# A change to a kernel

A Trainium2 kernel in raw Bass. Each change is traced through the code before it is run; then its result is given, and at the end why.

## The inputs

The reference program's inputs, by name, type and shape:

~~~text
x: float32 [6250, 128]
src: int32 [106250]
dst: int32 [106250]
edge_weight: float32 [106250]
L0_gnn_W1: float32 [257, 128]
L0_gnn_b1: float32 [128]
L0_gnn_W2: float32 [128, 128]
L0_gnn_b2: float32 [128]
L0_gnn_U1: float32 [256, 128]
L0_gnn_c1: float32 [128]
L0_gnn_U2: float32 [128, 128]
L0_gnn_c2: float32 [128]
L1_gnn_factors: float32 [6250, 128]
L1_gnn_Wm: float32 [256, 128]
L1_gnn_bm: float32 [128]
L1_gnn_Wc: float32 [256, 128]
L1_gnn_bc: float32 [128]
L2_gnn_W: float32 [4, 128, 32]
L2_gnn_a_l: float32 [4, 32]
L2_gnn_a_r: float32 [4, 32]
L3_gnn_W_in: float32 [2, 128, 128]
L3_gnn_W_out: float32 [2, 128, 128]
~~~

## The kernel

This version passes the check below. Parts that the changes do not touch are left out, as marked.

~~~python
from contextlib import ExitStack
import concourse.bass as bass
from concourse import mybir
P = 128
E = 106250
N = 6250
F = 128
HEADS = 4
HID = F // HEADS
EB = 512
CT = EB // P
NB = -(-E // EB)
NB += -NB % CT
EP = NB * EB
T = EP // P
TC = -(-T // P)
TL = T - (TC - 1) * P
NG = -(-N // EB)
NT = NG * CT
NP = NT * P
SLOTS = 4
STRETCH = 8
# ... lines 23 to 31 left out
def steps(eng, n, unroll, *pieces):
    last = max(lag for lag, _ in pieces)
    head = -(-(last + unroll) // unroll) * unroll
    main = max(head, n - n % unroll)
    def alone(i):
        for lag, f in pieces:
            if 0 <= i - lag < n:
                f((i - lag) // unroll, (i - lag) % unroll)
    for i in range(min(head, n + last)):
        alone(i)
    if main > head:
        with eng.Fori(head // unroll, main // unroll) as r:
            for u in range(unroll):
                for lag, f in pieces:
                    d = u - lag
                    f(r + d // unroll if d // unroll else r, d % unroll)
    for i in range(main, n + last):
        alone(i)
def gnn_program(nc, a, out):
# ... lines 51 to 55 left out
    def sem(name):
        return ctx.enter_context(nc.semaphore(name))
    def dram(name, shape, dt=F32):
        return nc.dram_tensor(name, shape, dt, kind="Internal").ap()
    with ctx:
        meta_d = dram("edge_meta", [4, EP], BF16)
        weight_d = dram("edge_weight_padded", [1, EP])
        dst_d = dram("dst_rows", [T, P])
        last_dst_d = dram("tile_last_dst", [1, T])
        start_d = dram("row_start", [1, NP + P])
        first_d = dram("receiver_rows", [EP, F])
        recv_d = dram("receiver_table", [NP, F])
        send_d = dram("sender_table", [NP, F])
        factor_d = dram("factor_table", [NP, F])
# ... lines 70 to 72 left out
        ident = sb("ident", [P, P])
# ... lines 74 to 86 left out
        wm = sb("wm", [P, 2, F]); bm = sb("bm", [P, 1]); wc = sb("wc", [P, 2, F]); bc = sb("bc", [P, 1])
# ... lines 88 to 90 left out
        gath_all = sb("gath", [P, 2 * STRETCH, CT, F + HEADS])
        gath = [gath_all[:, s, :, :] for s in range(2 * STRETCH)]
        recv = [sb(f"recv{s}", [P, CT, F]) for s in range(SLOTS)]
        meta = [sb(f"meta{s}", [P, 3, EB], BF16) for s in range(SLOTS)]
        rows = [sb(f"rows{s}", [P, CT, F + HEADS]) for s in range(SLOTS)]
        same = [sb(f"same{s}", [P, CT, P]) for s in range(2)]
        hid = [sb(f"hid{s}", [P, EB]) for s in range(2)]
# ... lines 98 to 114 left out
        bank = [ps(f"bank{k}") for k in range(8)]
        agg, aggT, y_nm, prod = recv[0:2], scan, recv[2:4], [sb(f"prod{s}", [P, EB]) for s in range(2)]
        xT_new, recv_o, firsts = den, same, gath
        v_done = sem("v_done")
        a_done = sem("a_done")
# ... lines 120 to 173 left out
        t_em = sem("t_em"); t_last = sem("t_last"); t_carry = sem("t_carry"); t_dlast = sem("t_dlast"); t_dcarry = sem("t_dcarry")
        t_sum = sem("t_sum"); t_weighted = sem("t_weighted")
        t_scoreT = sem("t_scoreT"); t_lastT = sem("t_lastT"); t_carryT = sem("t_carryT"); t_dlastT = sem("t_dlastT")
        t_dcarryT = sem("t_dcarryT")
        t_sumT = sem("t_sumT")
# ... lines 179 to 184 stand in the diff
            used = {"gath": 0, "x": 0}
            def carve(where, shape, dt=F32):
                n = shape[0] * (shape[1] if len(shape) > 1 else 1)
                words = n if dt != BF16 else n // 2
                flat = gath_all[:, :, :, :].rearrange("p s c f -> p (s c f)") if where == "gath" else x_nm[:, :, :].rearrange("p t f -> p (t f)")
                t = flat[:, used[where]:used[where] + words]
                used[where] += words
                t = t if dt == F32 else t.bitcast(dt)
                return t.rearrange("p (a b) -> p a b", b=shape[1]) if len(shape) > 1 else t
            dst_r, src_r = carve("x", [TC, P], I32), carve("x", [TC, P], I32)
            prev_r = psb("prev_r", [P, TC], I32)
            prev_f = psb("prev_f", [P, TC])
# ... lines 197 to 203 stand in the diff
            tail = psb("tail", [1, P])
            tiles = psb("tiles", [P, NT])
            tiles_i = psb("tiles_i", [P, NT], I32)
            inside = psb("inside", [P, NT])
            start_f = psb("start_f", [P, NT])
            end_f = psb("end_f", [P, NT])
            lone = psb("lone", [P, NT])
            start_t = psb("start_t", [NT, P])
            end_t = psb("end_t", [NT, P])
            found = xT[:, :].rearrange("p (t k) -> p t k", k=P)
            filled = sem("prep_filled"); zeroed = sem("prep_zeroed"); zero_ready = sem("prep_zero_ready")
            loaded = sem("prep_loaded"); ident_done = sem("ident_done")
            marked = sem("prep_marked"); written = sem("prep_written"); turned = sem("prep_turned")
            rows_f_ready = sem("prep_rows_f_ready"); p_done = sem("p_done"); turn_free = sem("prep_turn_free")
# ... lines 218 to 224 stand in the diff
            with nc.Block() as block:
                @block.sync
                def _(sp):
                    sp.wait_ge(filled, 3)
                    sp.sem_inc(filled, -3)
                    for r, t in ((dst_r, a["dst"]), (src_r, a["src"])):
                        sp.dma_start(r[:, 0:TC - 1, :], t[0:full * P].rearrange("(c p k) -> p c k", p=P, k=P)).then_inc(loaded, 16)
                        sp.dma_start(r[0:rest, TC - 1, :], t[full * P:(full + rest) * P].rearrange("(p k) -> p k", k=P)).then_inc(loaded, 16)
                        sp.dma_start(r[rest:rest + 1, TC - 1, 0:left], t[E - left:E].rearrange("(p k) -> p k", p=1)).then_inc(loaded, 16)
                    with nc.allow_non_contiguous_dma("one word of each tile"):
                        for c in range(TC):
                            lo, n = (1, P - 1) if c == 0 else (0, P if c < TC - 1 else rest + 1)
# ... lines 237 to 242 stand in the diff
                                   (w2[:, :], a["L0_gnn_W2"]), (b2[:, :], a["L0_gnn_b2"].partition_broadcast(P)),
# ... lines 244 to 250 stand in the diff
                                   (wh[:, :, :], a["L2_gnn_W"].rearrange("k f h -> f k h")),
                                   (al[:, :], a["L2_gnn_a_l"].rearrange("k h -> (k h)").partition_broadcast(P)),
                                   (ar[:, :], a["L2_gnn_a_r"].rearrange("k h -> (k h)").partition_broadcast(P)),
# ... lines 254 to 275 stand in the diff
                    sp.dma_start(start_d[0:1, NP:NP + P], tail[:, :]).then_inc(start_written, 16)
                    sp.wait_ge(start_written, 32)
                    sp.sem_inc(start_written, -32)
# ... lines 279 to 286 stand in the diff
                                    (t_er_free, 1), (t_cb_free, 1), (t_gath_free, 2 * STRETCH)):
                        sp.sem_inc(free, n)
                @block.scalar
# ... lines 290 to 300 stand in the diff
                    pool.memset(src_r[:, TC - 1, :], 0).then_inc(filled, 1)
                    pool.memset(prev_r[:, 1:TC], N).then_inc(p_done, 1)
                    pool.memset(prev_r[:, 0:1], -1).then_inc(p_done, 1)
                    pool.memset(ident[:, :], 0.0).then_inc(p_done, 1)
                    pool.memset(eps[:, :], LN_EPS).then_inc(p_done, 1)
                    pool.memset(over_head[:, :], 0.0).then_inc(p_done, 1)
                    pool.memset(tail[:, :], float(EP)).then_inc(p_done, 1)
                    pool.iota(node_i[:, :], pattern=[[P, NT]], base=0, channel_multiplier=1).then_inc(p_done, 1)
# ... lines 309 to 311 left out
                    pool.affine_select(out=ident[:, :], in_=ident[:, :], compare_op=ALU.not_equal, fill=1.0, base=0,
                                       pattern=[[-1, P]], channel_multiplier=1).then_inc(ident_done, 1)
                    pool.affine_select(out=over_head[:, :], in_=over_head[:, :], compare_op=ALU.not_equal, fill=1.0, base=0,
# ... lines 315 to 317 left out
                    for t in range(NT):
                        pool.indirect_dma_start(out=found[:, t, :], out_offset=None, in_=dst_d[:, :],
                                                in_offset=bass.IndirectOffsetOnAxis(ap=tiles_i[:, t:t + 1], axis=0),
                                                bounds_check=T - 1, oob_is_err=False).then_inc(found_in, 16)
                @block.vector
                def _(v):
                    def chain(ins):
# ... lines 325 to 337 stand in the diff
                    v.tensor_copy(first_dst[:, :], dst_r[:, :, 0]).then_inc(v_done, 1)
# ... lines 339 to 344 stand in the diff
                    v.sem_inc(v_done, -2)
                    chain(v.tensor_scalar(bar[:, :, :], goes[:, :, :], -1.0, BIG, ALU.add, ALU.mult))
                    chain(v.tensor_scalar(begins[:, :, :], goes[:, :, :], -1.0, 1.0, ALU.mult, ALU.add))
                    chain(v.memset(begins[:, :, 0:1], 0.0))
                    for c in range(TC):
                        v.tensor_tensor_scan(rank_f[:, c, :], begins[:, c, :], begins[:, c, :], 0.0, ALU.add, ALU.max).then_inc(v_done, 1)
                    v.wait_ge(v_done, TC)
                    v.sem_inc(v_done, -TC)
                    chain(v.tensor_copy(rank_b[:, :, :], rank_f[:, :, :]))
                    chain(v.tensor_scalar(begins[:, :, :], rank_f[:, :, :], 0.0, None, ALU.is_equal))
                    chain(v.tensor_tensor(begins[:, :, :], begins[:, :, :], goes[:, :, 0:1].to_broadcast([P, TC, P]), ALU.mult))
                    chain(v.tensor_scalar(first_b[:, :, :], begins[:, :, :], -1.0, BIG, ALU.add, ALU.mult))
# ... lines 357 to 359 left out
                    for c in range(TC):
                        n = P if c < TC - 1 else TL
                        v.wait_ge(turned, 1)
                        v.sem_inc(turned, -1)
                        v.tensor_copy(src_cols[:, c * P:c * P + n], bank[c % 2][:, 0:n])
                        v.tensor_copy(rank_cols[:, c * P:c * P + n], bank[c % 2][:, P:P + n]).then_inc(turn_free, 1)
                    v.wait_ge(ident_done, 2)
                    ones_at = over_head[:, :].rearrange("p (t h d) -> p t h d", h=HEADS, d=HID)[:, :, :, 0]
                    chain(v.reduce_sum(tile_of[:, :], ones_at, mybir.AxisListType.X))
                    chain(v.reduce_sum(head_of[:, :], ones_at.rearrange("p t h -> p h t"), mybir.AxisListType.X))
                    v.sem_inc(heads_ready, 1)
                    v.wait_ge(turned, 1)
                    v.sem_inc(turned, -1)
                    chain(v.tensor_copy(head_ofT[:, :], bank[4][0:HEADS, 0:P]))
                    v.wait_ge(lasts_in, 16)
# ... lines 375 to 382 stand in the diff
                    v.wait_ge(found_in, 16 * NT)
# ... lines 384 to 391 stand in the diff
                    v.sem_inc(turned, -1)
                    chain(v.tensor_copy(start_t[:, :], bank[2][0:NT, 0:P]))
                    v.sem_inc(start_out, 1)
                    v.wait_ge(turned, 1)
                    v.sem_inc(turned, -1)
                    chain(v.tensor_copy(end_f[:, :], bank[3][:, 0:NT]))
# ... lines 398 to 402 left out
                    chain(v.tensor_scalar(end_f[:, :], end_f[:, :], -1.0, 0.0, ALU.add, ALU.max))
                    chain(v.tensor_copy(end_i[:, :], end_f[:, :]))
                    chain(v.tensor_scalar(lone[:, :], mask[:, :], -FAR, FAR, ALU.mult, ALU.add))
                    chain(v.tensor_tensor(lone[:, :], lone[:, :], start_f[:, :], ALU.add))
                    chain(v.tensor_copy(start_i[:, :], lone[:, :]))
                @block.tensor
                def _(pe):
# ... lines 410 to 412 left out
                    for c in range(TC):
                        if c >= 2:
                            pe.wait_ge(turn_free, 1)
                            pe.sem_inc(turn_free, -1)
                        pe.transpose(bank[c % 2][:, 0:P], src_f[:, c, :], ident[:, :])
                        pe.transpose(bank[c % 2][:, P:2 * P], rank_f[:, c, :], ident[:, :]).then_inc(turned, 1)
# ... lines 419 to 424 stand in the diff
                    pe.wait_ge(end_in, 16)
                    pe.sem_inc(end_in, -16)
                    pe.transpose(bank[3][:, 0:NT], end_t[:, :], ident[0:NT, 0:NT]).then_inc(turned, 1)
# ... lines 428 to 436 stand in the diff
            norm = k in (1, 2, 3, 5)
            turn = k in (0, 1, 2, 3, 6)
            makes_recv = k in (0, 1, 2)
            by_matmul = k in (0, 1, 2, 6)
            wx, wa = {1: (u1[:, 0, :], u1[:, 1, :]), 2: (wc[:, 0, :], wc[:, 1, :]), 4: (w_in[:, 0, :], w_in[:, 1, :]),
                      5: (w_out[:, 0, :], w_out[:, 1, :])}.get(k, (None, None))
            back = u2 if k == 1 else ident
            w_tab = {0: w1[:, 0, :], 2: wh[:, :, :].rearrange("p k h -> p (k h)"), 6: wm[:, 1, :]}.get(k)
            w_recv = {0: w1[:, 1, :], 1: wm[:, 0, :]}.get(k)
            width = F + HEADS if k == 3 else F
            from_d = att_scan_d if k == 3 else scan_d
            to_d = {0: send_d, 2: att_d, 3: send_d, 4: send_d, 6: factor_d}.get(k)
            to_w = F + HEADS if k == 2 else F
            agg_ps, hid_ps, rows_ps, x_ps, tab_ps = bank[0:2], bank[2:4], bank[4:6], bank[6], bank[7]
# ... lines 451 to 453 left out
            groups = [(NG + 1 - s) // 2 for s in range(2)]
            with nc.Block() as block:
                @block.gpsimd
                def _(pool):
                    def gather(q, s):
                        pool.wait_ge(n_gath_free, 1)
                        pool.sem_inc(n_gath_free, -1)
                        pool.tensor_copy(idx[s][:, :], end_i[:, part(q, s, 2, CT)]).then_inc(n_idx, 1)
                        pool.wait_ge(n_idx, 1)
                        pool.sem_inc(n_idx, -1)
                        for c in range(CT):
                            pool.indirect_dma_start(out=gath[s][:, c, 0:width], out_offset=None, in_=from_d[:, :],
                                                    in_offset=bass.IndirectOffsetOnAxis(ap=idx[s][:, c:c + 1], axis=0),
                                                    bounds_check=EP - 1, oob_is_err=False).then_inc(node_got[s], 16)
                    def scatter(q, s):
                        pool.wait_ge(n_recv_sc, 1)
                        pool.sem_inc(n_recv_sc, -1)
                        pool.tensor_copy(idx[2 + s][:, :], start_i[:, part(q, s, 2, CT)]).then_inc(n_idx, 1)
                        pool.wait_ge(n_idx, 1)
                        pool.sem_inc(n_idx, -1)
                        for c in range(CT):
                            pool.indirect_dma_start(out=first_d[:, :],
                                                    out_offset=bass.IndirectOffsetOnAxis(ap=idx[2 + s][:, c:c + 1], axis=0),
                                                    in_=recv_o[s][:, c, :], in_offset=None,
                                                    bounds_check=EP - 1, oob_is_err=False).then_inc(scattered[s], 16)
                    work = [(0, gather)] * gathers + [(7 if gathers else 0, scatter)] * makes_recv
                    if work:
                        steps(pool, NG, 2, *work)
                    if makes_recv:
                        pool.wait_ge(n_recv_all, 1)
                        pool.sem_inc(n_recv_all, -1)
                        for c in range(TC):
                            pool.indirect_dma_start(out=firsts[c % SLOTS][:, c // SLOTS, 0:F], out_offset=None, in_=recv_d[:, :],
                                                    in_offset=bass.IndirectOffsetOnAxis(ap=first_dst[:, c:c + 1], axis=0),
                                                    bounds_check=NP - 1, oob_is_err=False).then_inc(firsts_got, 16)
                @block.sync
                def _(sp):
                    if k in (0, 6):
                        sp.wait_ge(n_load_ready, 1)
                        sp.sem_inc(n_load_ready, -1)
                        x_in, whole = (a["x"] if k == 0 else a["L1_gnn_factors"]), N // P
                        sp.dma_start(x_nm[:, 0:whole, :], x_in[0:whole * P, :].rearrange("(t p) f -> p t f", p=P)).then_inc(n_load, 16)
                        sp.dma_start(x_nm[0:N - whole * P, whole, :], x_in[whole * P:N, :]).then_inc(n_load, 16)
# ... lines 497 to 502 left out
                    def store_receivers(q, s):
                        sp.wait_ge(n_recv, 1)
                        sp.sem_inc(n_recv, -1)
                        sp.dma_start(recv_d[part(q, s, 2, EB), :].rearrange("(t p) f -> p t f", p=P), recv_o[s][:, :, :]).then_inc(n_recv_stored[s], 16)
# ... lines 507 to 509 left out
                    if makes_recv:
                        sp.wait_ge(n_scat_all, 1)
                        sp.sem_inc(n_scat_all, -1)
                        sp.wait_ge(firsts_got, 16 * (firsts_before + TC))
# ... lines 514 to 517 left out
                        sp.wait_ge(n_first_out, 16 * TC)
                        sp.sem_inc(n_first_out, -16 * TC)
                    if k == 5:
                        sp.wait_ge(n_tab, NG)
                        sp.sem_inc(n_tab, -NG)
                        whole = N // P
                        sp.dma_start(out[0:whole * P, :].rearrange("(t p) f -> p t f", p=P), x_nm[:, 0:whole, :]).then_inc(out_done, 16)
                        sp.dma_start(out[whole * P:N, :], x_nm[0:N - whole * P, whole, :]).then_inc(out_done, 16)
                        sp.wait_ge(out_done, 32)
                @block.vector
                def _(v):
                    def chain(ins, n=1):
                        ins.then_inc(v_done, 1)
                        v.wait_ge(v_done, n)
                        v.sem_inc(v_done, -n)
# ... lines 533 to 539 left out
                    def aggregate(q, s):
# ... lines 541 to 549 left out
                        elif k == 3:
# ... lines 551 to 554 left out
                            for c in range(CT):
                                ins = v.tensor_tensor(o[:, c, :].rearrange("p (h d) -> p h d", h=HEADS), g[:, c, :].rearrange("p (h d) -> p h d", h=HEADS),
                                                      h[:, c, :].unsqueeze(2).to_broadcast([P, HEADS, HID]), ALU.mult)
                                ins.then_inc(v_done, 1)
# ... lines 559 to 662 left out
                def _(act):
                    def chain(ins):
                        ins.then_inc(a_done, 1)
                        act.wait_ge(a_done, 1)
                        act.sem_inc(a_done, -1)
                    def keep_aggT(q, s):
# ... lines 669 to 671 left out
                        act.activation(aggT[s][:, :], agg_ps[s][:, :], ACT.Copy).then_inc(n_aggT, 1)
# ... lines 673 to 712 left out
                def _(pe):
                    def turn_agg(q, s):
                        pe.wait_ge(n_agg, 1)
                        pe.sem_inc(n_agg, -1)
                        for c in range(CT):
                            ins = pe.transpose(agg_ps[s][:, c * P:(c + 1) * P], agg[s][:, c, :], ident[:, :])
                        ins.then_inc(n_agg_turned, 1)
                    def product(q, s):
                        pe.wait_ge(n_aggT, 1)
                        pe.sem_inc(n_aggT, -1)
                        pe.matmul(hid_ps[s][:, :], wa, aggT[s][:, :], start=True, stop=False)
                        pe.matmul(hid_ps[s][:, :], wx, xT[:, part(q, s, 2, EB)], start=False, stop=True).then_inc(n_hid_ps, 1)
                    def product_rows(q, s):
# ... lines 726 to 729 left out
                        for c in range(CT):
                            ins = pe.matmul(rows_ps[s][:, c * P:(c + 1) * P], hid[s][:, c * P:(c + 1) * P], back[:, :], start=True, stop=True)
                        ins.then_inc(n_rows_ps, 1)
                    def turn_x(q, s):
# ... lines 734 to 737 left out
                        for c in range(CT):
                            ins = pe.transpose(x_ps[:, c * P:(c + 1) * P], x_new[s][:, c, :], ident[:, :])
                        ins.then_inc(n_x_turned_a, 1)
                    def tables(q, s):
                        pe.wait_ge(n_xT_new, 1)
                        pe.sem_inc(n_xT_new, -1)
                        for w, b, ready in ((w_tab, 7, n_tab_ps), (w_recv, recv_bank, n_recv_ps)):
# ... lines 745 to 748 left out
                            for c in range(CT):
                                ins = pe.matmul(bank[b][:, c * P:(c + 1) * P], xT_new[s][:, c * P:(c + 1) * P], w, start=True, stop=True)
                            ins.then_inc(ready, 1)
# ... lines 752 to 759 left out
        def edge_phase(k):
# ... lines 761 to 766 left out
            with nc.Block() as block:
# ... lines 768 to 780 left out
                def _(sp):
                    def load(q, s):
                        sp.wait_ge(e_meta_free, 1)
                        sp.sem_inc(e_meta_free, -1)
                        lo, hi = marks
                        sp.dma_start(meta[s][:, lo:hi, :], meta_d[lo:hi, part(q, s, SLOTS, EB)].partition_broadcast(P)).then_inc(meta_in[s], 16)
                        if expands:
                            sp.wait_ge(e_recv_free, 1)
                            sp.sem_inc(e_recv_free, -1)
                            sp.dma_start(recv[s][:, :, :], first_d[part(q, s, SLOTS, EB), :].rearrange("(c p) f -> p c f", p=P)).then_inc(recv_in[s], 16)
                            if k == 1:
                                sp.dma_start(wrow[s][:, :], weight_d[:, part(q, s, SLOTS, EB)]).then_inc(recv_in[s], 16)
                    def store(q, s):
                        sp.wait_ge(e_rows, 1)
                        sp.sem_inc(e_rows, -1)
                        sp.dma_start(scan_d[part(q, s, SLOTS, EB), :].rearrange("(c p) f -> p c f", p=P), rows[s][:, :, 0:F]).then_inc(stored[s], 16)
                    steps(sp, NB, SLOTS, (0, load), (5, store))
                @block.tensor
                def _(pe):
                    def senders(q, s):
# ... lines 801 to 809 left out
                        if k >= 4:
                            for c in range(CT):
                                ins = pe.transpose(b[:, c * P:(c + 1) * P], g[:, c, 0:F], ident[:, :])
                            ins.then_inc(e_pre, 1)
# ... lines 814 to 816 left out
                        for c in range(CT):
                            o = b[:, c * P:(c + 1) * P]
                            pe.matmul(o, g[:, c, 0:F], ident[:, :], start=k != 1, stop=False)
                            ins = pe.matmul(o, recv[s][:, c, :], same[s % 2][:, c, :], start=False, stop=k != 1 or c == CT - 1)
                        ins.then_inc(e_pre, 1)
                    def message(q, s):
# ... lines 823 to 826 left out
                        pe.matmul(msg_ps[s % 2][:, :], w2[:, :], hid[s % 2][:, :], start=True, stop=True).then_inc(e_msg, 1)
                    def turn_back(q, s):
# ... lines 829 to 832 left out
                        for c in range(CT):
                            ins = pe.transpose(back_ps[s % 2][:, c * P:(c + 1) * P], scan[s % 2][:, c * P:(c + 1) * P], ident[:, :])
                        ins.then_inc(e_back, 1)
                    steps(pe, NB, SLOTS, (0, senders), *[(1, message)] * (k == 1), (3 if expands else 2, turn_back))
                @block.scalar
                def _(act):
                    def chain(ins):
                        ins.then_inc(a_done, 1)
                        act.wait_ge(a_done, 1)
                        act.sem_inc(a_done, -1)
                    def indices(q, s):
                        act.activation(idx[s][:, :], src_cols[:, part(q, s, SLOTS, CT)], ACT.Copy).then_inc(e_idx, 1)
# ... lines 845 to 855 left out
                    def keep_rows(q, s):
# ... lines 857 to 862 left out
                        ins = act.activation(rows[s][:, :, 0:F], back_ps[s % 2][:, :].rearrange("p (c f) -> p c f", f=F), ACT.Copy)
# ... lines 864 to 875 left out
                def _(v):
                    def chain(ins):
                        ins.then_inc(v_done, 1)
                        v.wait_ge(v_done, 1)
                        v.sem_inc(v_done, -1)
                    def same_receiver(q, s):
# ... lines 882 to 885 left out
                        v.tensor_tensor(same[s % 2][:, :, :], meta[s][:, 1, :].rearrange("p (c e) -> p c e", e=P),
                                        rank_cols[:, part(q, s, SLOTS, CT)].unsqueeze(2).to_broadcast([P, CT, P]), ALU.is_equal).then_inc(e_same, 1)
# ... lines 888 to 912 left out
        def attention_phase():
            U, SB = 2 * STRETCH, STRETCH
            fac_ps, wv_ps, back_ps, er_ps, cb = bank[0:2], bank[2:4], bank[4:6], bank[6], bank[7]
            R = SB * CT
            with nc.Block() as block:
# ... lines 918 to 930 left out
                def _(sp):
# ... lines 932 to 934 left out
                    with nc.allow_non_contiguous_dma("one word of each tile"):
                        sp.dma_start(last_bar[:, :], meta_d[3, :].rearrange("(t e) -> t e", e=P)[:, P - 1].partition_broadcast(HEADS)).then_inc(t_marks, 16)
                    def load(q, s):
                        sp.wait_ge(e_meta_free, 1)
                        sp.sem_inc(e_meta_free, -1)
                        sp.dma_start(meta[s % SLOTS][:, 1:2, :], meta_d[1:2, part(q, s, U, EB)].partition_broadcast(P)).then_inc(meta_in[s % SLOTS], 16)
                        sp.wait_ge(e_recv_free, 1)
                        sp.sem_inc(e_recv_free, -1)
                        sp.dma_start(recv[s % SLOTS][:, :, :], first_d[part(q, s, U, EB), :].rearrange("(c p) f -> p c f", p=P)).then_inc(recv_in[s % SLOTS], 16)
                    def store(q, s):
                        sp.wait_ge(e_rows, 1)
                        sp.sem_inc(e_rows, -1)
                        sp.dma_start(att_scan_d[part(q, s, U, EB), :].rearrange("(c p) f -> p c f", p=P), rows[s % SLOTS][:, :, :]).then_inc(stored[s % SLOTS], 16)
                    steps(sp, NB, U, (0, load), (13, store))
                @block.tensor
                def _(pe):
                    def receiver_scores(q, s):
# ... lines 952 to 957 left out
                        for c in range(CT):
                            ins = pe.matmul(er_ps[:, c * HEADS:(c + 1) * HEADS], same[s % 2][:, c, :], recv[s % SLOTS][:, c, 0:F:HID], start=True, stop=True)
                        ins.then_inc(t_er, 1)
                    def stretch(q, s):
# ... lines 962 to 968 left out
                        pe.transpose(cb[:, 0:P], em[b][:, :], ident[:, :]).then_inc(t_scoreT, 1)
# ... lines 970 to 986 left out
                        pe.transpose(cb[:, 0:P], sum_c[:, :], ident[:, :]).then_inc(t_sumT, 1)
                    def turn_weighted(q, s):
# ... lines 989 to 992 left out
                        for c in range(CT):
                            ins = pe.transpose(wv_ps[s % 2][:, c * P:(c + 1) * P], gath[s][:, c, 0:F], ident[:, :])
                        ins.then_inc(e_msg, 1)
                        pe.wait_ge(e_pre_free, 1)
                        pe.sem_inc(e_pre_free, -1)
                        for c in range(CT):
                            t = (s % SB) * CT + c
                            ins = pe.matmul(fac_ps[s % 2][:, c * P:(c + 1) * P], over_head[:, t * P:(t + 1) * P], factor_c[s // SB][:, :], start=True, stop=True)
                        ins.then_inc(e_pre, 1)
                    def turn_back(q, s):
# ... lines 1003 to 1006 left out
                        for c in range(CT):
                            ins = pe.transpose(back_ps[s % 2][:, c * P:(c + 1) * P], scan[s % 2][:, c * P:(c + 1) * P], ident[:, :])
                        ins.then_inc(e_back, 1)
                    steps(pe, NB, U, (0, receiver_scores), (1, stretch), (9, turn_weighted), (11, turn_back))
                @block.scalar
                def _(act):
                    def chain(ins):
                        ins.then_inc(a_done, 1)
                        act.wait_ge(a_done, 1)
                        act.sem_inc(a_done, -1)
                    def indices(q, s):
                        act.activation(idx[s][:, :], src_cols[:, part(q, s, U, CT)], ACT.Copy).then_inc(t_idx, 1)
                    def stretch(q, s):
# ... lines 1020 to 1024 left out
                        act.activation(weight_c[:, :], below_c[:, :], ACT.Exp, scale=-1.0).then_inc(a_done, 1)
                        act.activation(factor_c[b][:, :], drop_c[:, :], ACT.Exp, scale=-1.0).then_inc(a_done, 1)
                        act.wait_ge(a_done, 2)
                        act.sem_inc(a_done, -2)
# ... lines 1029 to 1043 left out
                    def keep_rows(q, s):
# ... lines 1045 to 1050 left out
                        act.activation(rows[s % SLOTS][:, :, 0:F], back_ps[s % 2][:, :].rearrange("p (c f) -> p c f", f=F), ACT.Copy).then_inc(a_done, 1)
                        lo = (s % SB) * CT * HEADS
                        act.activation(rows[s % SLOTS][:, :, F:F + HEADS], sum_em[s // SB][:, lo:lo + CT * HEADS].rearrange("p (c h) -> p c h", h=HEADS), ACT.Copy).then_inc(a_done, 1)
                        act.wait_ge(a_done, 2)
                        act.sem_inc(a_done, -2)
# ... lines 1056 to 1062 left out
                def _(v):
                    def chain(ins):
                        ins.then_inc(v_done, 1)
                        v.wait_ge(v_done, 1)
                        v.sem_inc(v_done, -1)
                    v.wait_ge(t_marks, 16 * (2 * HEADS + 1))
                    v.sem_inc(t_marks, -(16 * (2 * HEADS + 1)))
                    def same_receiver(q, s):
# ... lines 1071 to 1074 left out
                        v.tensor_tensor(same[s % 2][:, :, :], meta[s % SLOTS][:, 1, :].rearrange("p (c e) -> p c e", e=P),
                                        rank_cols[:, part(q, s, U, CT)].unsqueeze(2).to_broadcast([P, CT, P]), ALU.is_equal).then_inc(e_same, 1)
                    def scores(q, s):
# ... lines 1078 to 1082 left out
                        lo = (s % SB) * CT * HEADS
# ... lines 1084 to 1087 left out
                    def stretch(q, s):
# ... lines 1089 to 1102 left out
                        chain(v.tensor_tensor_scan(max_carry[:, 1:R + 1], last_bar[:, part(q, b, 2, R)], cb[0:HEADS, P:P + R], max_carry[:, 0:1], ALU.add, ALU.max))
# ... lines 1104 to 1111 left out
                        chain(v.scalar_tensor_tensor(max_c[:, 1:P + 1], first, max_c[:, 0:1], max_in[:, :], ALU.add, ALU.max))
                        v.scalar_tensor_tensor(below_c[:, :], max_c[:, 1:P + 1], -1e9, scoreT, ALU.max, ALU.subtract).then_inc(v_done, 1)
                        v.scalar_tensor_tensor(drop_c[:, :], max_c[:, 0:P], -1e9, bar, ALU.max, ALU.add).then_inc(v_done, 1)
# ... lines 1115 to 1120 left out
                        v.tensor_tensor_scan(sum_in[:, :], factor_c[b][:, :], weight_c[:, :], 0.0, ALU.mult, ALU.add).then_inc(v_done, 1)
                        v.tensor_tensor_scan(left_c[:, :], factor_c[b][:, :], zero_c[:, :], 1.0, ALU.mult, ALU.add).then_inc(v_done, 1)
# ... lines 1123 to 1135 left out
                        chain(v.tensor_tensor_scan(sum_carry[:, 1:R + 1], last_c[:, R:2 * R], last_c[:, 0:R], sum_carry[:, 0:1], ALU.mult, ALU.add))
# ... lines 1137 to 1144 left out
                        chain(v.scalar_tensor_tensor(sum_c[:, :], left_c[:, :], carried[:, 0:1], sum_in[:, :], ALU.mult, ALU.add))
                        v.sem_inc(t_sum, 1)
                    def weigh(q, s):
                        lo = (s % SB) * CT * HEADS
                        w = weight_em[s // SB][:, lo:lo + CT * HEADS].rearrange("p (c h) -> p c h", h=HEADS).unsqueeze(3).to_broadcast([P, CT, HEADS, HID])
                        wh_rows = gath[s][:, :, 0:F].rearrange("p c (h d) -> p c h d", h=HEADS)
                        v.tensor_tensor(wh_rows, wh_rows, w, ALU.mult).then_inc(t_weighted, 1)
                    def add_up(q, s):
# ... lines 1153 to 1155 left out
                        v.sem_inc(e_hid, -1)
                        v.wait_ge(e_scan_free, 1)
                        v.sem_inc(e_scan_free, -1)
                        chain(v.tensor_tensor_scan(scan[s % 2][:, :], fac_ps[s % 2][:, :], hid[s % 2][:, :], scan[1 - s % 2][:, EB - 1:EB], ALU.mult, ALU.add))
                        v.sem_inc(e_pre_free, 1)
# ... lines 1161 to 1167 stand in the diff
                attention_phase()
            else:
                edge_phase(k)
            node_phase(k)
_INS = ['x', 'src', 'dst', 'edge_weight', 'L0_gnn_W1', 'L0_gnn_b1', 'L0_gnn_W2', 'L0_gnn_b2', 'L0_gnn_U1', 'L0_gnn_c1',
        'L0_gnn_U2', 'L0_gnn_c2', 'L1_gnn_factors', 'L1_gnn_Wm', 'L1_gnn_bm', 'L1_gnn_Wc', 'L1_gnn_bc', 'L2_gnn_W',
        'L2_gnn_a_l', 'L2_gnn_a_r', 'L3_gnn_W_in', 'L3_gnn_W_out']
def kernel(**inputs):
# ... lines 1176 to 1185 left out
    out = nc.dram_tensor("out_0_dram", (N, F), F32, kind="ExternalOutput").ap()
# ... lines 1187 to 1189 left out
~~~

## The check

Each version is built for the chip and then run in the instruction-level simulator with its race detector on. The run must end, and the outputs must be finite and agree with the reference within bounds. A version can fail by a data race, a semaphore race, a deadlock, NaN or inf, wrong values, a read of memory that it has not written, or a refusal by the build. The simulator fills memory that was never written with NaN and refuses most reads of bytes that still belong to an earlier tile. The race detector takes semaphore waits and drains, with what follows from them, as order. Queue order serves between TensorE's matmuls and transposes, except in the row-tile case below; on another engine it does not order a compute instruction's write after an earlier compute instruction's read, whatever the distance. It also counts as data races, when nothing orders them, two engines on one PSUM bank and 32-partition quadrant, reads included; two matmuls from different row tiles of one tiling mode into one bank and quadrant; and two Pool instructions in which different Q7 cores both read or both write the same 16 partitions, the cores being counted from each operand's start partition. A wait on an engine's compute instruction covers its earlier compute instructions. Most reads of SBUF or PSUM bytes last written under another tensor's name are refused, padding included.

## Change 1, to the kernel above

~~~diff
--- before.py
+++ after.py
@@ -179,6 +179,9 @@
         t_below = sem("t_below"); t_exp_v = sem("t_exp_v")
         t_exp_p = sem("t_exp_p")
         e_idx_free = sem("e_idx_free")
+        def part(q, s, unroll, n):
+            lo = q * (unroll * n) + s * n
+            return slice(lo, lo + n) if isinstance(q, int) else bass.ds(lo, n)
         with ExitStack() as pctx:
             def psb(name, shape, dt=F32):
                 return pctx.enter_context(nc.sbuf_tensor(name, shape, dt))
@@ -197,7 +200,7 @@
             goes, bar, rank_b, first_b = (carve("x", [TC, P], BF16) for _ in range(4))
             begins = carve("x", [TC, P])
             dst_f, src_f, rank_f = carve("gath", [TC, P]), carve("gath", [TC, P]), carve("gath", [TC, P])
-            zeros = carve("gath", [EP * F // P // 32])
+            zeros = carve("gath", [EP * F // P // (2 * NG)])
             lasts, junk = carve("gath", [T]), carve("gath", [T])
             node_i = psb("node_i", [P, NT], I32)
             node_f = psb("node_f", [P, NT])
@@ -218,7 +221,12 @@
             dst_written = sem("prep_dst_written"); lasts_in = sem("prep_lasts_in"); tiles_ready = sem("prep_tiles_ready")
             found_in = sem("prep_found_in"); start_ready = sem("prep_start_ready"); start_out = sem("prep_start_out")
             start_written = sem("prep_start_written"); end_in = sem("prep_end_in"); back_ready = sem("prep_back_ready")
-            weights_in = sem("weights_in"); heads_ready = sem("prep_heads_ready")
+            weights_in = sem("weights_in"); heads_ready = sem("prep_heads_ready"); dst_ready = sem("prep_dst_ready")
+            wm_in = sem("wm_in"); fac_in = [sem(f"fac_in{s}") for s in range(SLOTS)]
+            fac_last = same[0]; fac_last_ready = sem("fac_last_ready")
+            fac_turned = sem("fac_turned"); fac_tab = sem("fac_tab")
+            facT = sem("facT"); fac_bank_free = sem("fac_bank_free")
+            fac_stored = [sem(f"fac_stored{s}") for s in range(2)]
             full = (TC - 1) * P
             rest = E // P - full
             left = E % P
@@ -237,6 +245,7 @@
                             first = (c * P + lo - 1) * P
                             sp.dma_start(prev_r[lo:lo + n, c:c + 1],
                                          a["dst"][first:first + n * P].rearrange("(p k) -> p k", k=P)[:, P - 1:P]).then_inc(loaded, 16)
+                    sp.dma_start(wm[:, :, :], a["L1_gnn_Wm"].rearrange("(t p) n -> p t n", p=P)).then_inc(wm_in, 16)
                     for t, src in ((w1[:, 0, :], a["L0_gnn_W1"][0:F, :]), (w1[:, 1, :], a["L0_gnn_W1"][F:2 * F, :]),
                                    (w1w[:, :], a["L0_gnn_W1"][2 * F:2 * F + 1, :]),
                                    (b1[:, :], a["L0_gnn_b1"].rearrange("(p o) -> p o", o=1)),
@@ -244,7 +253,6 @@
                                    (u1[:, :, :], a["L0_gnn_U1"].rearrange("(t p) n -> p t n", p=P)),
                                    (c1[:, :], a["L0_gnn_c1"].rearrange("(p o) -> p o", o=1)),
                                    (u2[:, :], a["L0_gnn_U2"]), (c2[:, :], a["L0_gnn_c2"].partition_broadcast(P)),
-                                   (wm[:, :, :], a["L1_gnn_Wm"].rearrange("(t p) n -> p t n", p=P)),
                                    (bm[:, :], a["L1_gnn_bm"].rearrange("(p o) -> p o", o=1)),
                                    (wc[:, :, :], a["L1_gnn_Wc"].rearrange("(t p) n -> p t n", p=P)),
                                    (bc[:, :], a["L1_gnn_bc"].rearrange("(p o) -> p o", o=1)),
@@ -254,22 +262,26 @@
                                    (w_in[:, :, :], a["L3_gnn_W_in"].rearrange("t p n -> p t n")),
                                    (w_out[:, :, :], a["L3_gnn_W_out"].rearrange("t p n -> p t n"))):
                         sp.dma_start(t, src).then_inc(weights_in, 16)
+                    sp.wait_ge(dst_ready, 1)
+                    sp.sem_inc(dst_ready, -1)
+                    for c in range(TC):
+                        n = P if c < TC - 1 else TL
+                        sp.dma_start(dst_d[c * P:c * P + n, :], dst_f[0:n, c, :]).then_inc(dst_written, 16)
+                        with nc.allow_non_contiguous_dma("one word of each tile"):
+                            sp.dma_start(last_dst_d[0, c * P:c * P + n].rearrange("(p o) -> p o", o=1),
+                                         dst_f[0:n, c, P - 1:P]).then_inc(dst_written, 16)
+                    sp.wait_ge(dst_written, 32 * TC)
+                    sp.sem_inc(dst_written, -32 * TC)
+                    sp.dma_start(lasts[:, :], last_dst_d[0, :].partition_broadcast(P)).then_inc(lasts_in, 16)
                     sp.wait_ge(marked, 1)
                     sp.sem_inc(marked, -1)
                     for c in range(TC):
                         n = P if c < TC - 1 else TL
                         at = slice(c * P * P, (c * P + n) * P)
-                        sp.dma_start(dst_d[c * P:c * P + n, :], dst_f[0:n, c, :]).then_inc(dst_written, 16)
-                        with nc.allow_non_contiguous_dma("one word of each tile"):
-                            sp.dma_start(last_dst_d[0, c * P:c * P + n].rearrange("(p o) -> p o", o=1),
-                                         dst_f[0:n, c, P - 1:P]).then_inc(dst_written, 16)
                         for m, r in enumerate((goes, rank_b, bar, first_b)):
                             sp.dma_start(meta_d[m, at].rearrange("(p k) -> p k", k=P), r[0:n, c, :]).then_inc(written, 16)
                     sp.dma_start(weight_d[0:1, E:EP], zeros[0:1, 0:EP - E]).then_inc(written, 16)
                     sp.dma_start(weight_d[0, 0:E].rearrange("(p k) -> p k", k=1250), a["edge_weight"].rearrange("(p k) -> p k", k=1250)).then_inc(written, 16)
-                    sp.wait_ge(dst_written, 32 * TC)
-                    sp.sem_inc(dst_written, -32 * TC)
-                    sp.dma_start(lasts[:, :], last_dst_d[0, :].partition_broadcast(P)).then_inc(lasts_in, 16)
                     sp.wait_ge(start_out, 1)
                     sp.sem_inc(start_out, -1)
                     sp.dma_start(start_d[0, 0:NP].rearrange("(t p) -> t p", p=P), start_t[:, :]).then_inc(start_written, 16)
@@ -279,8 +291,8 @@
                     sp.dma_start(end_t[:, :], start_d[0, 1:NP + 1].rearrange("(t p) -> t p", p=P)).then_inc(end_in, 16)
                     sp.wait_ge(written, 16 * (4 * TC + 2))
                     sp.sem_inc(written, -(16 * (4 * TC + 2)))
-                    sp.wait_ge(weights_in, 16 * 19)
-                    sp.sem_inc(weights_in, -16 * 19)
+                    sp.wait_ge(weights_in, 16 * 18)
+                    sp.sem_inc(weights_in, -16 * 18)
                     for free, n in ((n_gath_free, 2), (n_agg_free, 2), (n_rows_free, 2), (n_x_bank_free, 1), (n_bank_free[7], 1), (n_bank_free[5], 1),
                                     (e_gath_free, SLOTS), (e_recv_free, SLOTS), (e_meta_free, SLOTS), (e_same_free, 2),
                                     (e_pre_free, 2), (e_hid_free, 2), (e_msg_free, 2), (e_scan_free, 2), (e_back_free, 2),
@@ -290,11 +302,47 @@
                 def _(act):
                     act.wait_ge(zero_ready, 1)
                     act.sem_inc(zero_ready, -1)
-                    z = first_d.rearrange("(p k r) f -> k p (r f)", p=P, k=32)
-                    for k in range(32):
-                        act.dma_start(z[k], zeros[:, :]).then_inc(zeroed, 16)
-                    act.wait_ge(zeroed, 16 * 32)
-                    act.sem_inc(zeroed, -16 * 32)
+                    act.sem_inc(fac_bank_free, 1)
+                    fac = a["L1_gnn_factors"]
+                    z = first_d.rearrange("(p k r) f -> p k (r f)", p=P, k=2 * NG)
+                    def fill(q, s):
+                        if not (isinstance(q, int) and q == 0 and s == 0):
+                            act.wait_ge(zeroed, 32)
+                            act.sem_inc(zeroed, -32)
+                        for j in range(2):
+                            lo = q * (2 * SLOTS) + (2 * s + j)
+                            z_at = z[:, lo:lo + 1, :] if isinstance(q, int) else z[:, bass.ds(lo, 1), :]
+                            act.dma_start(z_at, zeros.unsqueeze(1)).then_inc(zeroed, 16)
+                    def load(q, s):
+                        if isinstance(q, int) and q * SLOTS + s == NG - 1:
+                            act.wait_ge(fac_last_ready, 1)
+                            act.sem_inc(fac_last_ready, -1)
+                            act.dma_start(fac_last[0:N % EB, 0, :], fac[N - N % EB:N, :]).then_inc(fac_in[s], 16)
+                        else:
+                            act.dma_start(recv[s][:, :, :], fac[part(q, s, SLOTS, EB), :].rearrange("(t p) f -> p t f", p=P)).then_inc(fac_in[s], 16)
+                    def keep_turned(q, s):
+                        act.wait_ge(fac_turned, 1)
+                        act.sem_inc(fac_turned, -1)
+                        act.activation(hid[s % 2][:, :], bank[5 + s % 2][:, :], ACT.Copy).then_inc(facT, 1)
+                    def store(q, s):
+                        if not (isinstance(q, int) and q == 0 and s < 2):
+                            act.wait_ge(fac_stored[s % 2], 16)
+                            act.sem_inc(fac_stored[s % 2], -16)
+                        act.wait_ge(fac_tab, 1)
+                        act.sem_inc(fac_tab, -1)
+                        act.activation(rows[s % 2][:, :, 0:F], bank[7][:, :].rearrange("p (t f) -> p t f", f=F), ACT.Copy).then_inc(a_done, 1)
+                        act.wait_ge(a_done, 1)
+                        act.sem_inc(a_done, -1)
+                        act.sem_inc(fac_bank_free, 1)
+                        act.dma_start(factor_d[part(q, s, SLOTS, EB), :].rearrange("(t p) f -> p t f", p=P), rows[s % 2][:, :, 0:F]).then_inc(fac_stored[s % 2], 16)
+                    steps(act, NG, SLOTS, (0, load), (0, fill), (3, keep_turned), (4, store))
+                    act.wait_ge(zeroed, 32)
+                    act.sem_inc(zeroed, -32)
+                    for s in range(2):
+                        act.wait_ge(fac_stored[s], 16)
+                        act.sem_inc(fac_stored[s], -16)
+                    act.wait_ge(fac_bank_free, 1)
+                    act.sem_inc(fac_bank_free, -1)
                 @block.gpsimd
                 def _(pool):
                     pool.memset(dst_r[:, TC - 1, :], N).then_inc(filled, 1)
@@ -325,13 +373,15 @@
                         ins.then_inc(v_done, 1)
                         v.wait_ge(v_done, 1)
                         v.sem_inc(v_done, -1)
+                    chain(v.memset(zeros[:, :], 0.0))
+                    v.sem_inc(zero_ready, 1)
+                    chain(v.memset(fac_last[:, :, :], 0.0))
+                    v.sem_inc(fac_last_ready, 1)
                     for s in range(2):
                         chain(v.memset(scan[s][:, :], 0.0))
                     chain(v.memset(zero_c[:, :], 0.0))
                     chain(v.memset(max_carry[:, :], 0.0))
                     chain(v.memset(sum_carry[:, :], 0.0))
-                    chain(v.memset(zeros[:, :], 0.0))
-                    v.sem_inc(zero_ready, 1)
                     v.wait_ge(loaded, 16 * (6 + TC))
                     v.tensor_copy(dst_f[:, :, :], dst_r[:, :, :]).then_inc(v_done, 1)
                     v.tensor_copy(prev_f[:, :], prev_r[:, :]).then_inc(v_done, 1)
@@ -339,6 +389,7 @@
                     v.tensor_copy(node_f[:, :], node_i[:, :]).then_inc(v_done, 1)
                     v.wait_ge(v_done, 4)
                     v.sem_inc(v_done, -4)
+                    v.sem_inc(dst_ready, 1)
                     v.tensor_tensor(goes[:, :, 1:P], dst_f[:, :, 1:P], dst_f[:, :, 0:P - 1], ALU.is_equal).then_inc(v_done, 1)
                     v.tensor_tensor(goes[:, :, 0], dst_f[:, :, 0], prev_f[:, :], ALU.is_equal).then_inc(v_done, 1)
                     v.wait_ge(v_done, 2)
@@ -375,8 +426,8 @@
                     with v.Fori(0, NT) as t:
                         v.tensor_scalar(junk[:, :], lasts[:, :], node_f[:, bass.ds(t, 1)], None, ALU.is_lt, ALU.add,
                                         accum_out=tiles[:, bass.ds(t, 1)]).then_inc(v_done, 1)
-                        v.wait_ge(v_done, 1)
-                        v.sem_inc(v_done, -1)
+                    v.wait_ge(v_done, NT)
+                    v.sem_inc(v_done, -NT)
                     chain(v.tensor_scalar(tiles[:, :], tiles[:, :], float(T - 1), None, ALU.min))
                     chain(v.tensor_copy(tiles_i[:, :], tiles[:, :]))
                     v.sem_inc(tiles_ready, 1)
@@ -384,8 +435,8 @@
                     with v.Fori(0, NT) as t:
                         v.tensor_scalar(junk[:, 0:P], found[:, bass.ds(t, 1), :], node_f[:, bass.ds(t, 1)], None, ALU.is_lt, ALU.add,
                                         accum_out=inside[:, bass.ds(t, 1)]).then_inc(v_done, 1)
-                        v.wait_ge(v_done, 1)
-                        v.sem_inc(v_done, -1)
+                    v.wait_ge(v_done, NT)
+                    v.sem_inc(v_done, -NT)
                     chain(v.scalar_tensor_tensor(start_f[:, :], tiles[:, :], float(P), inside[:, :], ALU.mult, ALU.add))
                     v.sem_inc(start_ready, 1)
                     v.wait_ge(turned, 1)
@@ -419,6 +470,24 @@
                     pe.wait_ge(heads_ready, 1)
                     pe.sem_inc(heads_ready, -1)
                     pe.transpose(bank[4][0:HEADS, 0:P], head_of[:, :], ident[:, :]).then_inc(turned, 1)
+                    pe.wait_ge(wm_in, 16)
+                    pe.sem_inc(wm_in, -16)
+                    def turn(q, s):
+                        pe.wait_ge(fac_in[s], 16)
+                        pe.sem_inc(fac_in[s], -16)
+                        t = fac_last if isinstance(q, int) and q * SLOTS + s == NG - 1 else recv[s]
+                        for c in range(CT):
+                            ins = pe.transpose(bank[5 + s % 2][:, c * P:(c + 1) * P], t[:, c, :], ident[:, :])
+                        ins.then_inc(fac_turned, 1)
+                    def product(q, s):
+                        pe.wait_ge(facT, 1)
+                        pe.sem_inc(facT, -1)
+                        pe.wait_ge(fac_bank_free, 1)
+                        pe.sem_inc(fac_bank_free, -1)
+                        for c in range(CT):
+                            ins = pe.matmul(bank[7][:, c * P:(c + 1) * P], hid[s % 2][:, c * P:(c + 1) * P], wm[:, 1, :], start=True, stop=True)
+                        ins.then_inc(fac_tab, 1)
+                    steps(pe, NG, SLOTS, (0, turn), (1, product))
                     pe.wait_ge(start_ready, 1)
                     pe.sem_inc(start_ready, -1)
                     pe.transpose(bank[2][0:NT, 0:P], start_f[:, :], ident[:, :]).then_inc(turned, 1)
@@ -428,9 +497,6 @@
                     pe.wait_ge(turn_free, 2)
                     pe.sem_inc(turn_free, -2)
         started = {"node": 0, "scatter": 0, "firsts": 0, "edge": 0}
-        def part(q, s, unroll, n):
-            lo = q * (unroll * n) + s * n
-            return slice(lo, lo + n) if isinstance(q, int) else bass.ds(lo, n)
         def node_phase(k):
             gathers = 1 <= k <= 5
             dense = k in (1, 2, 4, 5)
@@ -1161,7 +1227,6 @@
                         v.sem_inc(e_hid_free, 1)
                         v.sem_inc(e_scan, 1)
                     steps(v, NB, U, (0, same_receiver), (1, scores), (1, stretch), (9, weigh), (10, add_up))
-        node_phase(6)
         node_phase(0)
         for k in range(1, 6):
             if k == 3:
~~~

### Trace

1. Hunks in order.
- `part` moves above the prep scope.
- `zeros` becomes `EP * F // P // (2 * NG)` words of `gath`.
- New semaphores: `dst_ready`, `wm_in`, `fac_in[4]`, `fac_last_ready`, `fac_turned`, `fac_tab`, `facT`, `fac_bank_free`, `fac_stored[2]`. `fac_last = same[0]`.
- The `wm` load gets its own semaphore, and `weights_in` falls from 19 to 18 DMAs.
- The `dst_d`, `last_dst_d` and `lasts` DMAs move before `marked`.
- ScalarE: fills `first_d` in 26 pieces and runs load, keep and store over `recv`, `hid[0:2]`, `rows[0:2]`, banks 5, 6 and 7, and `factor_d`.
- VectorE: memsets reordered, `fac_last` zeroed, `dst_ready` raised, and two `Fori` loops wait once for `NT`.
- TensorE: `turn` and `product` inserted before `start_ready`.
- `node_phase(6)` removed.

2. Constants: `NB`=208, `EP`=106496, `T`=832, `TC`=7, `TL`=64, `NG`=13, `NT`=52, `NP`=6656. `zeros` has 106496/26 = 4096 words. Is `gath` overrun? It holds 16·4·132 = 8448 words. The carves are 3·896 + 4096 + 2·832 = 8448, an exact fit. In `z`, r = 106496/(128·26) = 32 rows, or 4096 words, which matches `zeros.unsqueeze(1)` as [128,1,4096]. The `weight_d` tail needs 246 words of `zeros`. Closed.

3. `steps(act, 13, 4, ...)`: last lag 4, head 8, main 12. Trips 0 to 7 are plain, `Fori(2, 3)` gives 8 to 11, and the tail is 12 to 16. Fill index `q*8 + 2*s + j` runs over 0..25. The first fill skips the wait; each later one takes `zeroed` 32, both DMAs of the previous trip. That is 12 waits plus one after the loop, for 13 pairs. The full count is awaited, as the Trainium skill's DMA page requires.

4. Last load: i=12 gives q=3, s=0, both ints, so `q * SLOTS + s == NG - 1`. `N % EB` = 106, and `fac_last[0:106, 0, :]` receives rows 6144..6249. The rest was zeroed by `chain(v.memset(fac_last...))`, and ScalarE waits `fac_last_ready` before the DMA. TensorE's i=12 is also in its tail (head 8, main 12, tail 12 and 13), so both sides choose `fac_last`. In the loop i is at most 11, so no load passes row 6143. No unwritten bytes are read.

5. Is `recv[s]` overwritten while TensorE reads it? Load(4) is in trip 4; trip 3 ran keep_turned(0), which waited for `fac_turned` of turn(0). Load(8) likewise follows keep_turned(4). TensorE lowers `fac_in[s]` by 16 before the transposes that raise `fac_turned`, so the next load's increments come after the clear. At i=12, load(12) follows keep_turned(8). Closed.

6. Banks 5 and 6: turn(2) rewrites bank 5. TensorE's sequence is turn(0); turn(1), product(0); turn(2). Product(0) waits `facT`, attached to ScalarE's read of bank 5. While ScalarE reads bank 6 for i=1, turn(2) is in bank 5. The same holds at 9/11 and at 10/12. No bank is shared.

7. Bank 7: `act.sem_inc(fac_bank_free, 1)` admits product(0). Store(0) reads the bank, waits `a_done`, then raises it for product(1). There are 14 increments, 13 TensorE decrements, and one last ScalarE wait and clear. That last wait follows `fac_tab` of product(12), after TensorE's last decrement, so the two waiters are ordered. Closed.

8. `hid[0]`: keep_turned(2) is in trip 5, and trip 4's store(0) waited `fac_tab` of product(0). Middle: keep_turned(8) in trip 11 follows store(6) in trip 10. `rows[s % 2]`: stores 0 and 1 skip the wait, store(2) waits `fac_stored[0]`, and store(12) waits for store(10). The two final waits cover stores 12 and 11. Rows 0..6655 of `factor_d` are all written.

9. Can ScalarE and TensorE block each other? In trip i+3, keep_turned(i) needs turn(i), whose predecessor on TensorE is product(i-2). That needs keep_turned(i-2) and store(i-3), from trips i+1 and i. In trip i+4, keep_turned(i+1) precedes store(i), and turn(i+1) precedes product(i). No cycle. TensorE reaches this after `heads_ready`, which needs nothing from ScalarE. VectorE waits for `start_f`'s transpose only after raising `start_ready`. TensorE's `wm_in` DMA is issued early by sync. No deadlock.

10. Operands: transposes are fp32 [128,128] into 128 columns, four filling a 2 KiB bank. The product is `hid` by `wm[:, 1, :]`, each with `start=True, stop=True` into its own columns, so nothing accumulates across a cleared bit. ScalarE copies PSUM to SBUF, and DMA never touches PSUM.

11. `dst_ready` follows the wait for four copies, `dst_f` among them. The printed lines never rewrite `dst_f`. Sync waits `32 * TC` = 224 for 14 DMAs, then loads `lasts`. `found` reads `dst_d` only after `lasts_in` and `tiles_ready`; Pool's own wait is left out. Meta writes keep their count, 4·7+2 = 30 DMAs. Weights: the printed list less `wm` leaves 18. `wm` is awaited on TensorE before the block ends.

12. `Fori(0, NT)`: 52 `tensor_scalar` instructions each write all of `junk` and one column of `tiles`, now without a wait between them. Is that a race? Trip 0 writes `junk` and `tiles[:,0]`, trip 1 `junk` and `tiles[:,1]`, trip 51 `junk` and `tiles[:,51]`. `junk` is never read, and inputs `lasts` and `node_f` are not written in the loop, so no write follows a read and no read follows a write. What remains is a write after a write on one engine. The check names write-after-read as the case that queue order does not serve off TensorE. It does not plainly say the same of two writes. The Trainium skill's VectorE page has the next op start when the pipe has emptied, and its warning concerns stale reads. This is a real residual risk. `wait_ge(v_done, NT)` then covers all columns before `tiles` is read. The second loop writes `junk[:, 0:P]` after that wait and has the same form.

13. The removed `node_phase(6)` wrote `factor_d`, now written in prep and complete at block end. `node_phase(0)` reloads `x_nm`; the branch `k in (0, 6)` serves it too. The hidden lines that use `started` and pad `x_nm` are left out. `same[0]`, `recv`, `hid` and `rows` are reused under their own names, all consumers having been awaited.

14. Weighing: the pipeline's buffers, banks and counts close, and no certain fault appears. The riskiest new access is `junk`, rewritten back to back; no semaphore orders it, only VectorE's in-order writes with no reader. After it comes bank 7, closed by `fac_bank_free`. The forecast is a pass, with a data race on `junk` as the main alternative.

Verdict before the run: it passes the check (chance of passing: 66 in 100).

### Result

The version failed with a data race.

~~~text
RaceCondition: Single-core race (core 0)
WRITE(gath) without proper synchronization with prior op WRITE(gath) which is DVE instruction #46, but this WRITE is only synchronized with DVE instructions through #45.
Prior Instruction I-704 : DVE TensorScalarPtr out=[dt.float32@gath_set+7616:[[8448, 128], [1, 832]], dt.float32@tiles_set:R[DVE_tmp_702][[52, 128], [1, 1]]] in=[dt.float32@gath_set+6784:[[8448, 128], [1, 832]], dt.float32@node_f_set:R[DVE_tmp_705][[52, 128], [1, 1]]] op0=AluOpType.is_lt reverse0=False op1=AluOpType.add reverse1=False apply_transpose=False is_tensor_scalar_addr=False is_scalar_tensor_tensor=False is_tensor_tensor_scan=False negate_second_output=False  update:S[v_done]++1
Current Instruction I-704 : DVE TensorScalarPtr out=[dt.float32@gath_set+7616:[[8448, 128], [1, 832]], dt.float32@tiles_set:R[DVE_tmp_702][[52, 128], [1, 1]]] in=[dt.float32@gath_set+6784:[[8448, 128], [1, 832]], dt.float32@node_f_set:R[DVE_tmp_705][[52, 128], [1, 1]]] op0=AluOpType.is_lt reverse0=False op1=AluOpType.add reverse1=False apply_transpose=False is_tensor_scalar_addr=False is_scalar_tensor_tensor=False is_tensor_tensor_scan=False negate_second_output=False  update:S[v_done]++1
~~~

## Trying a fix

Step 12 found it: I-704 is the first loop's `tensor_scalar`, whose `junk` lies at gath_set+7616, 832 wide. DVE instruction #46 wrote it, and the next trip is synchronized only through #45. `junk[:, 0:P]` in the second loop needs the same per-trip wait; `gath` has no spare words.

~~~diff
--- before.py
+++ after.py
@@ -427,6 +427,6 @@
                         v.tensor_scalar(junk[:, :], lasts[:, :], node_f[:, bass.ds(t, 1)], None, ALU.is_lt, ALU.add,
                                         accum_out=tiles[:, bass.ds(t, 1)]).then_inc(v_done, 1)
-                    v.wait_ge(v_done, NT)
-                    v.sem_inc(v_done, -NT)
+                        v.wait_ge(v_done, 1)
+                        v.sem_inc(v_done, -1)
                     chain(v.tensor_scalar(tiles[:, :], tiles[:, :], float(T - 1), None, ALU.min))
                     chain(v.tensor_copy(tiles_i[:, :], tiles[:, :]))
@@ -436,6 +436,6 @@
                         v.tensor_scalar(junk[:, 0:P], found[:, bass.ds(t, 1), :], node_f[:, bass.ds(t, 1)], None, ALU.is_lt, ALU.add,
                                         accum_out=inside[:, bass.ds(t, 1)]).then_inc(v_done, 1)
-                    v.wait_ge(v_done, NT)
-                    v.sem_inc(v_done, -NT)
+                        v.wait_ge(v_done, 1)
+                        v.sem_inc(v_done, -1)
                     chain(v.scalar_tensor_tensor(start_f[:, :], tiles[:, :], float(P), inside[:, :], ALU.mult, ALU.add))
                     v.sem_inc(start_ready, 1)
~~~

Each trip now waits for its own `tensor_scalar` before the next writes `junk`, and `v_done` rises and falls by one in each of the `NT` trips, so it is zero after both loops. No buffer or other count changes. The remaining risk is a second fault that the early stop hid, in the new factor pipeline or in left-out lines of `node_phase(0)` that relied on `node_phase(6)`. The printed counts close, so a pass is likely. Chance of passing: 84 in 100.

The patched version passed the check.

The run confirms that a wait in each trip clears the message and that no other fault follows it; the patched version was not run on a chip. The wait is real order, so the patch cures the fault. It gives up both hunks that waited once for `NT`; the rest of change 1 stays. The wait in the second loop was not tested alone.

## Why change 1 failed

The check grants order through semaphore waits and drains, and among compute instructions lets queue order serve only between TensorE's matmuls and transposes, except in the row-tile case. The message shows that this holds for two writes on VectorE as well as for a write after a read. Before the change, `v.wait_ge(v_done, 1)` inside each trip gave the loops that order.

A chip would likely not be harmed: no printed line reads `junk`, each trip has its own column of `tiles` or `inside`, and the wait for 52 precedes their use. The pipeline flush is no support for this: the Trainium skill's VectorE page adds that a next op that is not held starts earlier, and by its model these trips, whose operands keep the same start partitions, are not held by one another.

The trace in hindsight. Step 12 went wrong. It found the exact pair, then left it as an open risk because the check "does not plainly say the same of two writes". The check's list of what counts as order was enough to decide the case, since neither a wait nor a drain stood between the two writes. That `junk` is never read bears on harm, not on whether the detector sees two unordered writes. Step 12 also took it that the next op starts when the pipe has emptied, and left out the exception, given above, for an op that is not held. Step 14 then relied on "VectorE's in-order writes", an order the check does not grant.

Step 9 has a small slip: `store(i-3)` runs in trip i+1 (lag 4), not trip i. Both it and `keep_turned(i-2)` still come before trip i+3, so the absence of a cycle holds. The pass of the patched version agrees with the steps that closed the new pipeline's buffers, banks and counts.

To carry over. When a per-trip wait on VectorE is moved behind a loop, check every output for bytes that another trip writes or reads, scratch that nobody reads included. This race detector wants a semaphore wait or a drain between two such accesses, even where the values cannot matter.
